# A change to a kernel

A Trainium2 kernel in raw Bass. Each change is traced through the code before it is run; then its result is given, and at the end why.

## The inputs

From the reference program:

~~~python
kernel_name = 'mk_adj_resnorm_d4_adj_128_c7d676'
~~~

The reference program's inputs, by name, type and shape:

~~~text
x: float32 [2708, 128]
adj: float32 [2708, 2708]
L0_gnn_W: float32 [128, 128]
L0_gnn_a: float32 [256, 1]
L1_gnn_W: float32 [128, 128]
L1_gnn_b: float32 [128]
L2_gnn_W: float32 [128, 128]
L2_gnn_a: float32 [64]
L3_gnn_msg_w: float32 [128, 256]
L3_gnn_msg_b: float32 [128]
L3_gnn_upd_w: float32 [128, 256]
L3_gnn_upd_b: float32 [128]
L3_gnn_ln_w: float32 [128]
L3_gnn_ln_b: float32 [128]
~~~

## The kernel

This version passes the check below. Parts that the changes do not touch are left out, as marked.

~~~python
from contextlib import ExitStack
import concourse.bass as bass
from concourse import mybir
F32 = mybir.dt.float32
BF16 = mybir.dt.bfloat16
I32 = mybir.dt.int32
U32 = mybir.dt.uint32
ALU = mybir.AluOpType
ACT = mybir.ActivationFunctionType
AX = mybir.AxisListType
P = 128
D = 128
HEADS, HD = 4, 32
# ... lines 14 to 16 left out
BANK = 512
NB = 22
SEGS = 8
SEG = 340
W2 = D + HEADS
# ... lines 22 to 28 stand in the diff
CAP = 3
EDGE = 2 * 64 + 65
GROUPS2 = [(0, 4), (4, 4), (8, 4), (12, 4), (16, 3), (19, 2), (21, 1)]
# ... lines 32 to 37 left out
O1, O2, O3 = 2 * D + 1, D + HEADS, 3 * D
# ... lines 39 to 45 left out
    def __init__(self, eng, sem, per_call=0, always=None):
        self.eng, self.sem, self.per_call, self.always = eng, sem, per_call, always
# ... lines 48 to 51 left out
    def done(self, instruction, apart=False):
        instruction.then_inc(self.sem, 1)
        self.count += 1
        if apart:
            wait_apart(self.eng, self.always, [(self.sem, self.base + self.count)])
        else:
            self.eng.wait_ge(self.sem, self.base + self.count)
def build(nc, x, xT, adj, adjT, w0, w0T, a0, w1T, b1, w2, w2T, a2, wsT, wdT, msg_b, u1T, u2T, upd_b, ln_w, ln_b, out):
    N = x.shape[0]
    LAST = N - P * (NB - 1)
# ... lines 62 to 73 left out
    with ctx:
        def sb(name, shape, dt=F32, life=ctx):
            return life.enter_context(nc.sbuf_tensor(name, shape, dt))
        def sem(name):
            return ctx.enter_context(nc.semaphore(name))
        def flat(buffer, at, n, w):
            return buffer[:, :, :].rearrange("p a b -> p (a b)")[:, at:at + n * w].rearrange("p (n w) -> p n w", w=w)
        def rn(n):
            return P if n < NB - 1 else LAST
        chunks = [(c, min(BANK, N - c)) for c in range(0, N, BANK)]
        CH = len(chunks)
        def blocks_of(c):
            return list(range(4 * c, min(4 * c + 4, NB)))
        def mm(pe, dst, lhsT, rhs, start, stop):
            return pe.matmul(dst, lhsT, rhs, start=start, stop=stop, skip_group_check=True)
        ident, ones = sb("ident", [P, P]), sb("ones", [P, P])
        others, before = sb("others", [P, P]), sb("before", [P, P])
        owned = sb("owned", [P, NB])
        iota = sb("iota", [P, CAP * P])
# ... lines 93 to 99 stand in the diff
        a0_s, a2_s = sb("a0_s", [P, 1]), sb("a2_s", [P, 2 * HEADS])
        w3c, u2T_s = sb("w3c", [P, 3 * D]), sb("u2T_s", [P, D])
        b1_b, b3_b = sb("b1_b", [P, D]), sb("b3_b", [P, 2 * D])
        lnw_b, lnb_b = sb("lnw_b", [P, D]), sb("lnb_b", [P, D])
        wa_sum, thr = sb("wa_sum", [P, 1]), sb("thr", [P, 1])
        flag = sb("flag", [P, 1], I32)
        X = sb("X", [P, NB, D])
# ... lines 107 to 109 left out
        T8, diag = T9[:, :, 0:TOP], T9[:, :, TOP]
# ... lines 111 to 113 left out
        u3 = sb("u3", [P, NB, 4], BF16)
        w3 = sb("w3", [P, NB, 32], BF16)
        zd = sb("zd", [P, NB, 2])
# ... lines 117 to 121 left out
        dinv = sb("dinv", [P, 2, NB])
# ... lines 123 to 137 left out
        ring = sb("ring", [P, RING, N], life=life)
        binT = sb("binT", [P, 2, N], BF16, life=life)
        rows = sb("rows", [P, ROWS, N], life=life)
        xT_s = sb("xT_s", [P, NB * D], life=life)
# ... lines 142 to 148 left out
        j64 = sb("j64", [P, SEGS * 8], life=life)
        look = sb("look", [P, TOP, SEGS * 8], life=life)
        found = sb("found", [P, TOP], life=life)
# ... lines 152 to 158 stand in the diff
        layer2_life = ExitStack()
        G2 = sb("G2", [P, NB, D], life=layer2_life)
        sum2 = sb("sum2", [P, 2, 4, D], life=layer2_life)
# ... lines 162 to 207 left out
        ps = ctx.enter_context(nc.psum_tensor("ps", [P, 8 * BANK], F32))
        def bank(b, at=0, width=BANK):
            return ps[:, b * BANK + at:b * BANK + at + width]
        acc = ps[:, 6 * BANK:6 * BANK + D]
        trn = ps[:, 6 * BANK + D:6 * BANK + 2 * D]
        prj = ps[:, 7 * BANK:8 * BANK]
        list_bank = ps[:, 6 * BANK + BANK // 2:8 * BANK].rearrange("p (k e) -> p k e", e=BANK // 2)
        threes = [(q, min(3, GP - q)) for q in range(0, GP, 3)]
        def yps(g):
            return ps[:, 3 * g * BANK:3 * g * BANK + GP * D].rearrange("p (q d) -> p q d", d=D)
        def p2ps(c, m):
            at, w = (6 + c % 2) * BANK, D + 2 * HEADS
            return ps[:, at:at + m * w].rearrange("p (q w) -> p q w", w=w)
        s_const = sem("s_const")
        s_w, s_x, s_w2, s_diag, s_xl = sem("s_w"), sem("s_x"), sem("s_w2"), sem("s_diag"), sem("s_xl")
        s_ring = [sem(f"s_ring{b}") for b in range(RING)]
        s_rows = [sem(f"s_rows{b}") for b in range(ROWS)]
        s_later = [sem(f"s_later{b}") for b in range(ROWS)]
        s_n2, s_n3, s_out = sem("s_n2"), sem("s_n3"), [sem("s_out_a"), sem("s_out_b")]
# ... lines 227 to 248 stand in the diff
        s_x2T, s_x2, s_x2c, s_p2, s_yT, s_c1 = sem("s_x2T"), sem("s_x2"), sem("s_x2c"), sem("s_p2"), sem("s_yT"), sem("s_c1")
        g_w, g_wa, g_was, g_wac, g_u, g_uc = sem("g_w"), sem("g_wa"), sem("g_was"), sem("g_wac"), sem("g_u"), sem("g_uc")
        g_in = {l: sem(f"g_in_{l}") for l in (1, 0, 2, 3)}
# ... lines 252 to 264 left out
        def layer1_io(sp, r):
            for h in range(2):
                sp.dma_start(own1_all[:, h::2, :],
                             bass.AP(own1.tensor, rows_of(0, h) * O1, [[O1, P], [PAIR * O1, PAIRS], [1, O1]])).then_inc(s_o1a, 16)
# ... lines 269 to 280 left out
        def layer1_act(act, r):
            for at, m in chunks:
                act.activation(g_xT[:, at:at + m], ps[:, at:at + m], ACT.Copy).then_inc(s_yc, 1)
            for g in range(2):
                act.wait_ge(s_mvg, 2 * r + g + 1)
                act.activation(stdg[:, g * GP:(g + 1) * GP], mvg[:, g * GP:(g + 1) * GP, 1], ACT.Sqrt,
                               bias=eps[:, 0:1]).then_inc(s_sg, 1)
# ... lines 288 to 290 left out
                act.activation(x2T[:, :, :], yps(g), ACT.Copy).then_inc(s_x2c, 1)
                for c, (q, m) in enumerate(threes):
                    act.wait_ge(s_p2, 8 * r + 4 * g + c + 1)
                    src = p2ps(c, m)
                    n = g * GP + q
                    act.activation(n2t[:, n:n + m, :], src[:, :, 0:W2], ACT.Copy)
                    act.activation(o2t[:, n:n + m, D:O2], src[:, :, W2:W2 + HEADS], ACT.Copy).then_inc(s_p2c, 1)
        def layer1_pe(pe, r):
            pe.wait_ge(s_yc, len(chunks) * (r + 1))
# ... lines 300 to 367 left out
        def general_sp(sp):
# ... lines 369 to 373 left out
            def last_two(table, src):
                sp.dma_start(table[N - P + OWN[1]:N, :], src[OWN[1]:P, :]).then_inc(g_last, 16)
            def first(n, it, h):
                sp.dma_start(grows[:, 0, 0:N], adj[bass.ds(rows_of(it, h), P), :]).then_inc(g_in[1], 16)
# ... lines 378 to 385 left out
            sp.dma_start(u1_b[:, :], epem[0].rearrange("n a -> (n a)").partition_broadcast(P)).then_inc(g_w, 16)
            sp.dma_start(cols[:, 1, :], epem[1].rearrange("n a -> (n a)").partition_broadcast(P)).then_inc(g_w, 16)
            def turns(n, l, table, w):
                def one(m, at, K):
                    sp.dma_start(G[:, 0:K, 0:w], table[bass.ds(at, K), :].partition_broadcast(P)).then_inc(g_rows[l], 16)
                    apart(sp, (g_prod[l], m + 1))
                every_turn(sp, n, one)
            def layer0(n, it, h):
                start = rows_of(it, h)
                sp.dma_start(grows[:, 0, 0:N], adj[bass.ds(start, P), :]).then_inc(g_in[0], 16)
                sp.dma_start(cols[:, 0, :], adjT[bass.ds(start, P), :]).then_inc(g_in[0], 16)
                sp.dma_start(xo[:, :], x[bass.ds(start, P), :]).then_inc(g_in[0], 16)
# ... lines 398 to 406 left out
            for c in range(HEADS):
                for h in range(2):
                    sp.dma_start(bass.AP(sj[c].tensor, rows_of(0, h), [[1, OWN[h]], [PAIR, PAIRS], [1, 1]]),
                                 n2t[0:OWN[h], h::2, D + c:D + c + 1], allow_slow_non_contiguous=True).then_inc(g_st[2], 16)
                sp.dma_start(sj[c][N - P + OWN[1]:N, :], n2t[OWN[1]:P, NB - 1, D + c:D + c + 1]).then_inc(g_st[2], 16)
            sp.wait_ge(g_st[2], 16 * 3 * HEADS)
            def layer2(n, it, h):
                start = rows_of(it, h)
                sp.dma_start(cols[:, 0, :], adj[bass.ds(start, P), :]).then_inc(g_in[2], 16)
                sp.dma_start(in2[:, :], own2[bass.ds(start, P), :]).then_inc(g_in[2], 16)
                for c in range(HEADS):
                    sp.dma_start(u1_b[:, :], sj[c].rearrange("n a -> (n a)").partition_broadcast(P)).then_inc(g_sj, 16)
# ... lines 419 to 426 left out
            sp.wait_ge(g_st[2], 16 * 3 * HEADS + 32 * NB)
            sp.wait_ge(g_last, 80)
            def layer3(n, it, h):
                start = rows_of(it, h)
                sp.dma_start(grows[:, 0, 0:N], adj[bass.ds(start, P), :]).then_inc(g_in[3], 16)
                sp.dma_start(in3[:, :], own3[bass.ds(start, P), :]).then_inc(g_in[3], 16)
# ... lines 433 to 439 left out
        def general_act(act):
            for half, u_of in enumerate((u1_b[:, :], cols[:, 1, :])):
                for c, (at, m) in enumerate(chunks):
                    act.wait_ge(g_u, CH * half + c + 1)
                    act.activation(u_of[:, at:at + m], ps[:, at:at + m], ACT.Copy).then_inc(g_uc, 1)
            def layer0(n, it, h):
                act.wait_ge(g_dve[0], step(n, DVE0, "scores"))
                act.activation(grows[:, 1, 0:N], grows[:, 1, 0:N], ACT.Exp, bias=gnmx[:, 0:1], accum_out=Z[:, 0:1]).then_inc(g_act[0], 1)
                act.wait_ge(g_dve[0], step(n, DVE0, "stats"))
                act.activation(gstd[:, 1:2], dsum[:, :], ACT.Sqrt)
                act.activation(gstd[:, 0:1], gmv[:, 1:2], ACT.Sqrt, bias=eps[:, 0:1]).then_inc(g_act[0], 1)
                act.wait_ge(g_pe[0], step(n, PE0, "trn"))
                act.activation(xTb[:, :], trn, ACT.Copy).then_inc(g_act[0], 1)
# ... lines 453 to 455 left out
            def layer2(n, it, h):
# ... lines 457 to 461 left out
                act.activation(gstd[:, 0:1], gmv[:, 1:2], ACT.Sqrt, bias=eps[:, 0:1]).then_inc(g_act[2], 1)
                act.wait_ge(g_pe[2], step(n, PE2, "trn"))
                act.activation(xTb[:, :], trn, ACT.Copy).then_inc(g_act[2], 1)
            every_block(act, layer2)
            def layer3(n, it, h):
# ... lines 467 to 471 left out
                act.activation(xTb[:, :], acc, ACT.Copy).then_inc(g_act[3], 1)
                act.wait_ge(g_dve[3], step(n, DVE3, "nf"))
                act.activation(t2[:, :], t[:, :], ACT.Gelu).then_inc(g_act[3], 1)
                for name in ("stats", "stats2"):
                    act.wait_ge(g_dve[3], step(n, DVE3, name))
                    act.activation(gstd[:, 0:1], gmv[:, 1:2], ACT.Sqrt, bias=eps[:, 0:1]).then_inc(g_act[3], 1)
            every_block(act, layer3)
        def general_pe(pe):
            pe.wait_ge(g_w, 48)
            mm(pe, ps[:, 0:2], w0T_s[:, :], a0g[:, :], True, True).then_inc(g_wa, 1)
            pe.wait_ge(g_wac, 2)
            for half in range(2):
                for c, (at, m) in enumerate(chunks):
                    if half:
                        pe.wait_ge(g_uc, c + 1)
                    mm(pe, ps[:, at:at + m], wag[:, half, :], g_xT[:, at:at + m], True, True).then_inc(g_u, 1)
# ... lines 488 to 499 left out
            def layer0(n, it, h):
# ... lines 501 to 503 left out
                pe.transpose(trn, o1[:, 0:D], ident[:, :]).then_inc(g_pe[0], 1)
                pe.wait_ge(g_act[0], step(n, ACT0, "xTb"))
                mm(pe, prj[:, 0:D], xTb[:, :], w1T_s[:, :], True, True).then_inc(g_pe[0], 1)
# ... lines 507 to 512 left out
            def layer2(n, it, h):
                pe.wait_ge(g_dve[2], head_step(n, HEADS - 1, 3))
                sums(n, 2, False)
                pe.wait_ge(g_dve[2], step(n, DVE2, "normal"))
                pe.transpose(trn, o3[:, 0:D], ident[:, :]).then_inc(g_pe[2], 1)
                pe.wait_ge(g_act[2], step(n, ACT2, "xTb"))
                mm(pe, prj[:, 0:3 * D], xTb[:, :], w3c[:, :], True, True).then_inc(g_pe[2], 1)
            every_block(pe, layer2)
            def layer3(n, it, h):
# ... lines 522 to 524 left out
                mm(pe, prj[:, 0:D], xTb[:, :], u2T_s[:, :], True, True).then_inc(g_pe[3], 1)
            every_block(pe, layer3)
        def general_dve(dve):
            dve.wait_ge(g_wa, 1)
            dve.memset(zero[:, :], 0.0).then_inc(g_was, 1)
            dve.tensor_copy(wa1[:, :], ps[:, 0:2]).then_inc(g_was, 1)
            dve.wait_ge(g_was, 2)
            for half in range(2):
                dve.tensor_scalar(wag[:, half, :], ones[:, :], wa1[:, half:half + 1], None, ALU.mult).then_inc(g_wac, 1)
# ... lines 534 to 596 left out
            dve.wait_ge(g_st[2], 16 * 3 * HEADS)
            d2 = Steps(dve, g_dve[2], DVE2["table"], s_const)
            def layer2(n, it, h):
# ... lines 600 to 604 left out
                for c in range(HEADS):
                    dve.wait_ge(g_sj, n * (16 * HEADS) + 16 * (c + 1))
# ... lines 607 to 626 left out
                dve.wait_ge(g_st[2], n * 32 + (16 * 3 * HEADS + 32))
# ... lines 628 to 659 left out
        def in_first(j):
            return 16 * (j // RING + 1)
# ... lines 662 to 673 left out
        def own_columns(n):
            return slice(n * P, n * P + rn(n))
# ... lines 676 to 683 left out
        def _(sp):
# ... lines 685 to 687 left out
            sp.dma_start(xT_s[:, 0:N], xT).then_inc(s_x, 16)
            def load_ring(j):
                sp.dma_start(ring[0:rn(j), j % RING, :], adjT[j * P:j * P + rn(j), :]).then_inc(s_ring[j % RING], 16)
            def load_rows(n):
                if n >= ROWS:
                    sp.wait_ge(v_row, n - ROWS + 1)
                sp.dma_start(rows[0:rn(n), n % ROWS, :], adj[n * P:n * P + rn(n), :]).then_inc(s_rows[n % ROWS], 16)
# ... lines 695 to 715 stand in the diff
                sp.wait_ge(p_l1, j - RING + 1)
                sp.wait_ge(c_neg, j - RING + 1)
                load_ring(j)
            for c in range(CH):
                blocks = blocks_of(c)
                sp.wait_ge(c_pr, c + 1)
                full = [n for n in blocks if n < NB - 1]
                sp.dma_start(bass.AP(near2f.tensor, blocks[0] * P * D, [[D, P], [P * D, len(full)], [1, D]]),
                             hwu[:, blocks[0]:blocks[0] + len(full), 0:D]).then_inc(s_n2, 16)
                if NB - 1 in blocks:
                    sp.dma_start(near2f[P * (NB - 1):N, :], hwu[0:LAST, NB - 1, 0:D]).then_inc(s_n2, 16)
            for g, (first, count) in enumerate(GROUPS2):
                sp.wait_ge(c_d, g + 1)
                if first < NB - 1:
                    sp.dma_start(bass.AP(near3.tensor, first * P * D, [[D, P], [P * D, count], [1, D]]),
                                 pd3[:, first:first + count, 0:D]).then_inc(s_n3, 16)
                else:
                    sp.dma_start(near3[P * (NB - 1):N, :], pd3[0:LAST, NB - 1, 0:D]).then_inc(s_n3, 16)
# ... lines 734 to 741 left out
        @block.gpsimd
        def _(pool):
            pool.memset(ident[:, :], 0.0).then_inc(k_set, 1)
# ... lines 745 to 751 stand in the diff
                      allow_small_or_imprecise_dtypes=True).then_inc(k_set, 1)
            pool.iota(offs[:, :], pattern=[[SEG, SEGS], [0, 8]], base=0, channel_multiplier=0,
                      allow_small_or_imprecise_dtypes=True).then_inc(k_set, 1)
            pool.iota(ecol[:, :], pattern=[[P, CAP]], base=1, channel_multiplier=1,
                      allow_small_or_imprecise_dtypes=True).then_inc(k_set, 1)
            pool.iota(rowid[:, :], pattern=[[P, NB]], base=0, channel_multiplier=1,
                      allow_small_or_imprecise_dtypes=True).then_inc(k_set, 1)
            pool.wait_ge(v_set, 1)
            pool.iota(edges[:, 0:NB:2, EDGE - 1], pattern=[[0, NG3]], base=0, channel_multiplier=1,
# ... lines 761 to 767 stand in the diff
                               pattern=[[-1, P]], channel_multiplier=1).then_inc(k_set, 1)
            pool.affine_select(out=before[:, :], in_=before[:, :], compare_op=ALU.is_gt, fill=0.0, base=0,
                               pattern=[[1, P]], channel_multiplier=-1).then_inc(k_set, 1)
            for h, blocks in ((0, owned[:, 0:NB:2]), (1, owned[:, 1:NB - 1:2])):
                pool.affine_select(out=blocks, in_=blocks, compare_op=ALU.is_gt, fill=0.0, base=OWN[h],
                                   pattern=[[0, PAIRS - h]], channel_multiplier=-1).then_inc(k_set, 1)
            def all_begun(so_far):
                if so_far:
                    pool.wait_ge(o_g, so_far)
# ... lines 777 to 789 stand in the diff
                    pool.wait_ge(v_pos, n + 1)
                elif n + ROWS < NB:
                    pool.wait_ge(v_row, n + 1)
                    pool.dma_start(rows[0:rn(n + ROWS), n % ROWS, :],
                                   adj[(n + ROWS) * P:(n + ROWS) * P + rn(n + ROWS), :]).then_inc(s_later[n % ROWS], 16)
                    pool.wait_ge(v_pos, n + 1)
                else:
                    pool.wait_ge(v_pos, n + 1)
                lk = Steps(pool, o_look)
# ... lines 799 to 807 left out
                pool.tensor_copy(IX[0:r, n, :], found[0:r, :]).then_inc(o_ix, 1)
# ... lines 809 to 827 left out
                    all_begun(NB + (2 * TOP + CAP) * g + CAP + TOP * (n % 2))
                    for k in range(TOP):
                        gather(G3[0:rn(n), n % QUEUE3, k, :], near3[:, :], IX[0:rn(n), n, k:k + 1], s_g[n % QUEUE3])
# ... lines 831 to 846 stand in the diff
                m, r = (3, P) if g < 7 else (1, LAST)
# ... lines 848 to 866 stand in the diff
            act.wait_ge(s_xl, 32)
            def scale_hw(p):
                j = NB - 1 - p
                act.activation(hwu[0:rn(j), j, 0:D], hwu[0:rn(j), j, 0:D], ACT.Copy, scale=wts[0:rn(j), 0, j:j + 1]).then_inc(c_hws, 1)
            def sign0(p):
                j = NB - 1 - p
                act.wait_ge(s_ring[j % RING], in_layer0(j))
                if p >= 2:
                    act.wait_ge(p_z, p - 1)
                act.activation(binT[0:rn(j), p % 2, :], ring[0:rn(j), j % RING, :], ACT.Sign).then_inc(c_sg, 1)
# ... lines 877 to 882 left out
            def acc_copy(past, c, func):
# ... lines 884 to 887 left out
                act.activation(accT[:, c % 2, 0:m], ps[:, at:at + m], func).then_inc(c_acc, 1)
            def deviations(past, c):
                b = blocks_of(c)
                act.wait_ge(v_mv, past + c + 1)
                act.activation(std[:, b[0]:b[-1] + 1], mv[:, b[0]:b[-1] + 1, 1], ACT.Sqrt, bias=eps[:, 0:1]).then_inc(c_std, 1)
            def normal(past, c):
                act.wait_ge(v_nm, past + c + 1)
                for q, n in enumerate(blocks_of(c)):
                    last = act.activation(X[0:rn(n), n, :], tt[0:rn(n), c % 2, q, :], ACT.Identity, bias=nmr[0:rn(n), n:n + 1],
                                          scale=rstd[0:rn(n), n:n + 1])
                last.then_inc(c_x, 1)
            def transposed_copy(past, c, free, per_chunk):
# ... lines 900 to 902 left out
                m = chunks[c][1]
                act.activation(xcT[:, c % 2, 0:m], bank(c, 0, m), ACT.Copy).then_inc(c_xT, 1)
            def projected1(c):
# ... lines 906 to 912 stand in the diff
                    act.wait_ge(p_z, NB)
                    act.activation(zsb[:, 0, :], bank(6), ACT.Copy).then_inc(c_zs, 1)
# ... lines 915 to 921 stand in the diff
                    projected1(s - 4)
                if 0 <= s - 2 < CH:
                    deviations(0, s - 2)
                    normal(0, s - 2)
# ... lines 926 to 931 stand in the diff
                act.activation(binT[0:rn(j), j % 2, :], ring[0:rn(j), j % RING, :], ACT.Relu, scale=-1.0,
                               accum_out=negs[0:rn(j), j:j + 1]).then_inc(c_neg, 1)
            def projected2(c):
# ... lines 935 to 937 left out
                last = act.activation(hwu[:, full[0]:full[-1] + 1, 0:D],
                                      bank(6 + c % 2, 0, len(full) * D).rearrange("p (q w) -> p q w", w=D), ACT.Copy)
                if NB - 1 in b:
                    last = act.activation(hwu[0:LAST, NB - 1, 0:D], bank(6 + c % 2, len(full) * D, D)[0:LAST, :], ACT.Copy)
# ... lines 942 to 952 left out
            def deviations2(g):
# ... lines 954 to 956 left out
                act.activation(std[:, b], mv[:, b, 1], ACT.Sqrt, bias=eps[:, 0:1]).then_inc(c_std, 1)
            deviations2(0)
            for g, (first, count) in enumerate(GROUPS2):
# ... lines 960 to 962 left out
                act.activation(x3T[:, :, :].rearrange("p n d -> p (n d)")[:, first * P:first * P + m], bank(2 + g % 2, 0, m),
                               ACT.Copy).then_inc(c_xT, 1)
# ... lines 965 to 967 left out
                act.activation(pd3[0:r, b, 0:D], bank(g % 2, 0, count * D)[0:r, :].rearrange("p (q w) -> p q w", w=D),
                               ACT.Copy).then_inc(c_d, 1)
# ... lines 970 to 978 left out
            def aggregated(g):
# ... lines 980 to 982 left out
                act.activation(aggS[:, g % 2, 0:P + rn(2 * g + 1)], bank(5, 0, P + rn(2 * g + 1)), ACT.Copy).then_inc(c_aggS, 1)
# ... lines 984 to 988 left out
            def deviations3(g):
                for k in range(2):
                    act.wait_ge(v_mv, 2 * CH + len(GROUPS2) + 2 * g + k + 1)
                    act.activation(std[:, 2 * g:2 * g + 2], mv[:, 2 * g:2 * g + 2, 1], ACT.Sqrt, bias=eps[:, 0:1]).then_inc(c_std, 1)
# ... lines 993 to 1005 left out
        def _(pe):
            pe.wait_ge(s_w, 16 * 3)
            mm(pe, bank(6, 0, 1), w0T_s[:, :], a0_s[:, :], True, True).then_inc(p_wa, 1)
            pe.wait_ge(v_wa, 1)
            pe.wait_ge(s_x, 16)
            for g in range(8):
                if g >= 2:
                    pe.wait_ge(c_hw, g - 1)
# ... lines 1014 to 1039 stand in the diff
            mm(pe, bank(7, P, 2), ones[0:2, :], gm[0:2, 0:2], True, True).then_inc(p_gm, 1)
            def share0(j, c):
                at, m = chunks[c]
                return mm(pe, ps[:, at:at + m], hwu[0:rn(j), j, 0:D], ring[0:rn(j), j % RING, at:at + m], j == NB - 1, j == 0)
            def weight_sums(p):
                j = NB - 1 - p
                pe.wait_ge(c_sg, NB + p + 1)
                for c, (at, m) in enumerate(chunks):
                    to, b = quarter(c)
                    last = mm(pe, bank(b, 0, m)[to, :], w3[0:rn(j), j, :], binT[0:rn(j), p % 2, at:at + m], p == 0, p == NB - 1)
                last.then_inc(p_z, 1)
            issued = 0
            for p in range(MAIN0):
                j = NB - 1 - p
                pe.wait_ge(c_hws, p + 1)
                pe.wait_ge(s_ring[j % RING], in_layer0(j))
# ... lines 1056 to 1058 left out
                if p == 0:
                    pe.wait_ge(v_w3, 1)
# ... lines 1061 to 1063 left out
            def tail0(c):
                for j in range(TAIL - 1, -1, -1):
                    if c == 0:
                        pe.wait_ge(c_hws, NB - j)
                        pe.wait_ge(s_ring[j % RING], in_layer0(j))
# ... lines 1069 to 1094 left out
            def shares1_until(k):
                pe.wait_ge(c_hw1, k + 1)
# ... lines 1097 to 1103 left out
            for s in range(SLOTS):
                if s < CH:
                    tail0(s)
# ... lines 1107 to 1116 stand in the diff
                        q = 2 if b < 2 else 1
                        last = mm(pe, bank(7, 16, 8).rearrange("p (q b) -> p b q", b=4)[:, b, 0:q], zsb[0:64, 1, b * P:(b + 1) * P],
                                  selz[0:64, 0:q], True, True)
                    last.then_inc(p_sum, 1)
# ... lines 1121 to 1125 left out
                    project1(s - 3)
                if 0 <= s - 4 < CH - 1:
                    shares1_until(s - 4)
# ... lines 1129 to 1134 stand in the diff
            def tail1(c):
                for j in range(MAIN1, NB):
                    if c == 0:
                        pe.wait_ge(s_ring[j % RING], in_layer1(j))
                    last = share1(j, c)
                last.then_inc(p_tail, 1)
            def project2(c):
# ... lines 1142 to 1144 left out
                for q, n in enumerate(blocks_of(c)):
                    last = mm(pe, bank(6 + c % 2, q * D, D)[0:rn(n), :], xcT[:, c % 2, q * P:q * P + rn(n)], w2c[:, 0:D], True, True)
# ... lines 1147 to 1159 left out
            mm(pe, bank(7, NB, NB), ones[:, :], rank[:, 1, :], True, True).then_inc(p_rank, 1)
# ... lines 1161 to 1221 left out
            def aggregate(n):
                r = rn(n)
                pe.wait_ge(v_agg, n + 1)
                mm(pe, bank(5, n % 2 * P, r), agg[0:r, n % 2, :], ident[0:r, 0:r], False, n % 2 == 1).then_inc(p_agg, 1)
# ... lines 1226 to 1254 left out
            mm(pe, prj[:, 0:1], ones[:, :], bads[:, :], True, True).then_inc(s_bad, 1)
# ... lines 1256 to 1259 left out
        def _(dve):
            few = Steps(dve, v_few)
            dve.memset(a2_s[:, :], 0.0)
            dve.memset(ones[:, :], 1.0)
# ... lines 1264 to 1267 left out
            dve.memset(selz[:, :], 0.0)
            dve.memset(zsb[:, :, :], 0.0)
# ... lines 1270 to 1275 stand in the diff
            dve.memset(bad[:, :], 0.0)
            dve.memset(zd[:, NB - 1, :], 0.0)
            dve.memset(dinv[:, :, :], 0.0).then_inc(v_set, 1)
            dve.wait_ge(v_set, 1)
            for q in range(4):
                dve.memset(selz[32 * q:32 * q + 32, q:q + 1], 1.0)
            dve.memset(T8[:, NB - 1, 0:1], 1.0).then_inc(v_set, 1)
# ... lines 1283 to 1291 stand in the diff
            few.done(dve.tensor_copy(u3[:, :, 1], uf[:, 0, :]))
            few.done(dve.tensor_tensor(uf[:, 1, :], uf[:, 0, :], u3[:, :, 1], ALU.subtract))
            dve.tensor_copy(u3[:, :, 2], uf[:, 1, :]).then_inc(v_u3, 1)
# ... lines 1295 to 1299 left out
            def extract_segment(n, s):
                if s == 0:
# ... lines 1302 to 1305 left out
                    own = rows[0:rn(n), n % ROWS, own_columns(n)]
# ... lines 1307 to 1310 left out
            def extract_rest(n):
                r = rn(n)
                V, places8 = V64[0:r, n % 2, :], pos8[0:r, n % 2, :]
                places_of(n, SEGS - 1).then_inc(v_row, 1)
# ... lines 1315 to 1320 stand in the diff
                dve.tensor_copy(posf[0:r, n, :], places8).then_inc(v_pos, 1)
            def extract(first, last):
                for piece in range(first, last):
# ... lines 1324 to 1330 left out
            dve.wait_ge(p_w2a, 1)
            dve.tensor_copy(w2c[:, D:D + 2 * HEADS], bank(7, 0, 2 * HEADS)).then_inc(v_w2a, 1)
            dve.tensor_reduce(wa_sum[:, :], bank(7, 0, 2 * HEADS), AX.X, ALU.add, apply_absolute_value=True).then_inc(v_w2a, 1)
# ... lines 1334 to 1347 stand in the diff
            dve.wait_ge(p_gm, 1)
            dve.tensor_reduce(gm[0:2, 2:3], bank(7, 0, P)[0:2, :], AX.X, ALU.max).then_inc(v_e, 1)
            dve.wait_ge(v_e, 2)
            dve.tensor_scalar(gm[0:2, 0:2], ident[0:2, 0:2], gm[0:2, 2:3], None, ALU.mult).then_inc(v_e, 1)
            dve.wait_ge(p_gm, 2)
            dve.tensor_scalar(nmx0[:, :], bank(7, P, 1), -1.0, None, ALU.mult).then_inc(v_e, 1)
            dve.tensor_copy(gsum[:, :], bank(7, P, 2))
            dve.wait_ge(c_w, 1)
            few.done(dve.tensor_copy(w3[:, :, 0], wts[:, 0, :]))
            few.done(dve.tensor_tensor(wts[:, 1, :], wts[:, 0, :], w3[:, :, 0], ALU.subtract))
            few.done(dve.tensor_copy(w3[:, :, 1], wts[:, 1, :]))
            few.done(dve.tensor_tensor(wts[:, 2, :], wts[:, 1, :], w3[:, :, 1], ALU.subtract))
# ... lines 1360 to 1368 stand in the diff
                few.done(last)
                for q, n in enumerate(blocks_of(c)):
                    last = dve.bn_aggr(mv[0:rn(n), n, :], st6[0:rn(n), q, :])
                last.then_inc(v_mv, 1)
            def scales(past, c):
                b = slice(blocks_of(c)[0], blocks_of(c)[-1] + 1)
                dve.wait_ge(c_std, past + c + 1)
                few.done(dve.reciprocal(rstd[:, b], std[:, b]))
                dve.scalar_tensor_tensor(out=nmr[:, b], in0=mv[:, b, 0], scalar=-1.0, in1=rstd[:, b], op0=ALU.mult,
# ... lines 1378 to 1384 stand in the diff
                dve.wait_ge(p_t, c + 1)
                if c >= 2:
                    dve.wait_ge(c_x, c - 1)
                for q, n in enumerate(blocks_of(c)):
                    r = rn(n)
                    last = dve.scalar_tensor_tensor(out=tt[0:r, c % 2, q, :], in0=bank(c, q * D, D)[0:r, :], scalar=rz0[0:r, 1, n:n + 1],
                                                    in1=X[0:r, n, :], op0=ALU.mult, op1=ALU.add)
                few.done(last)
                stats(c)
                scales(0, c)
# ... lines 1395 to 1404 stand in the diff
                if c >= 2:
                    dve.wait_ge(c_x, CH + c - 1)
                for q, n in enumerate(blocks_of(c)):
                    r = rn(n)
                    last = dve.scalar_tensor_tensor(out=tt[0:r, c % 2, q, :], in0=bank(c, q * D, D)[0:r, :], scalar=dinv[0:r, 1, n:n + 1],
                                                    in1=X[0:r, n, :], op0=ALU.mult, op1=ALU.add)
# ... lines 1411 to 1413 left out
            dve.wait_ge(v_pos, NB)
            past8 = edges[:, :, SEGS * 8:2 * SEGS * 8]
            few.done(dve.tensor_scalar(more[:, 0, :, :], past8, 0.0, None, ALU.is_gt))
            few.done(dve.tensor_tensor_scan(more[:, 1, :, :].rearrange("p n k -> p (n k)"),
                                           ones[:, 0:1].broadcast_to([P, NB * SEGS * 8]),
# ... lines 1419 to 1422 left out
            dve.wait_ge(s_diag, 32)
            dve.wait_ge(o_ix, NB)
# ... lines 1425 to 1500 left out
            def update(g):
                b = slice(2 * g, 2 * g + 2)
                dve.wait_ge(c_h, g + 1)
                dve.tensor_tensor(t3[:, :, :], hh[:, :, :], X[:, b, :], ALU.add).then_inc(v_h, 1)
# ... lines 1505 to 1519 left out
            def checks():
# ... lines 1521 to 1537 left out
                dve.tensor_reduce(bads[:, :], bad[:, :], AX.X, ALU.add).then_inc(s_bad, 1)
# ... lines 1539 to 1554 left out
            def aggregate(n):
# ... lines 1556 to 1560 left out
                dve.tensor_reduce(agg[0:r, n % 2, :], at.rearrange("p k d -> p d k"), AX.X, ALU.add).then_inc(v_agg, 1)
# ... lines 1562 to 1594 left out
    D = a["x"].shape[1]
# ... lines 1596 to 1614 left out
~~~

## The check

Each version is built for the chip and then run in the instruction-level simulator with its race detector on. The run must end, and the outputs must be finite and agree with the reference within bounds. A version can fail by a data race, a semaphore race, a deadlock, NaN or inf, wrong values, a read of memory that it has not written, or a refusal by the build. The simulator fills memory that was never written with NaN and refuses most reads of bytes that still belong to an earlier tile.

## Change 1, to the kernel above

~~~diff
--- before.py
+++ after.py
@@ -22,7 +22,8 @@
 RING = 8
 ROWS = 2
 EARLY = 4
-AHEAD = 13
+AHEAD = 15
+LATE = 13
 TAIL = 7
 TAIL1 = 6
 TOP = 8
@@ -93,7 +94,7 @@
         places = sb("places", [P, SEGS * 8])
         offs = sb("offs", [P, SEGS * 8])
         ecol = sb("ecol", [P, CAP])
-        sel, selz = sb("sel", [4, 2]), sb("selz", [P, 4])
+        selz = sb("selz", [P, 4])
         eps = sb("eps", [P, 1])
         w0T_s, w0a, w1T_s = sb("w0T_s", [P, D]), sb("w0a", [P, D + 1]), sb("w1T_s", [P, D])
         w2c = sb("w2c", [P, D + 2 * HEADS])
@@ -152,7 +153,6 @@
         life.close()
         hw1 = xT_s[:, :].rearrange("p (n d) -> p n d", d=D)
         w2T_s = accT[:, 0, 0:D]
-        S = X[:, :, :].rearrange("p n d -> p (n d)")
         life = ExitStack()
         pd3 = sb("pd3", [P, NB, 2 * D], life=life)
         x3T = sb("x3T", [P, NB, P], life=life)
@@ -227,22 +227,22 @@
         s_g = [sem(f"s_g{b}") for b in range(8)]
         s_go = [sem("s_go_a"), sem("s_go_b")]
         k_set = sem("k_set")
-        (p_wa, p_hw, p_e, p_eT, p_ecol, p_gm, p_w2a) = (sem("p_wa"), sem("p_hw"), sem("p_e"), sem("p_eT"), sem("p_ecol"),
+        (p_wa, p_hw, p_e, p_ecol, p_gm, p_w2a) = (sem("p_wa"), sem("p_hw"), sem("p_e"), sem("p_ecol"),
                                                               sem("p_gm"), sem("p_w2a"))
         p_l0, p_z, p_sum, p_hw1, p_l1 = sem("p_l0"), sem("p_z"), sem("p_sum"), sem("p_hw1"), sem("p_l1")
         p_tail, p_t, p_xT, p_pr = sem("p_tail"), sem("p_t"), sem("p_xT"), sem("p_pr")
         p_rank, p_list, p_d = sem("p_rank"), sem("p_list"), sem("p_d")
         p_agg, p_opre, p_sums, p_nf = sem("p_agg"), sem("p_opre"), sem("p_sums"), sem("p_nf")
-        c_hw, c_sg, c_eT, c_w, c_hws, c_zs = sem("c_hw"), sem("c_sg"), sem("c_eT"), sem("c_w"), sem("c_hws"), sem("c_zs")
+        c_hw, c_sg, c_w, c_hws, c_zs = sem("c_hw"), sem("c_sg"), sem("c_w"), sem("c_hws"), sem("c_zs")
         c_acc, c_std, c_x, c_xT, c_hw1, c_pr = sem("c_acc"), sem("c_std"), sem("c_x"), sem("c_xT"), sem("c_hw1"), sem("c_pr")
         c_neg, c_dinv, c_d = sem("c_neg"), sem("c_dinv"), sem("c_d")
         c_msg, c_msgo, c_aggS, c_h = sem("c_msg"), sem("c_msgo"), sem("c_aggS"), sem("c_h")
-        v_few, v_set, v_wa, v_u3, v_w2a, v_eT, v_e, v_w3 = (sem("v_few"), sem("v_set"), sem("v_wa"), sem("v_u3"), sem("v_w2a"),
-                                                            sem("v_eT"), sem("v_e"), sem("v_w3"))
+        v_few, v_set, v_wa, v_u3, v_w2a, v_e, v_w3 = (sem("v_few"), sem("v_set"), sem("v_wa"), sem("v_u3"), sem("v_w2a"),
+                                                      sem("v_e"), sem("v_w3"))
         v_max, v_row, v_pos, v_rs, v_mv, v_nm = sem("v_max"), sem("v_row"), sem("v_pos"), sem("v_rs"), sem("v_mv"), sem("v_nm")
         v_rank, v_M, v_list, v_A, v_win, v_x3 = sem("v_rank"), sem("v_M"), sem("v_list"), sem("v_A"), sem("v_win"), sem("v_x3")
         v_h, v_out, v_s, v_pre, v_agg = sem("v_h"), sem("v_out"), sem("v_s"), sem("v_pre"), sem("v_agg")
-        o_S, o_look, o_ix, o_g = sem("o_S"), sem("o_look"), sem("o_ix"), sem("o_g")
+        o_look, o_ix, o_g = sem("o_look"), sem("o_ix"), sem("o_g")
         s_bad, s_flag = sem("s_bad"), sem("s_flag")
         s_o1a, s_p2c, s_st2, s_st2o, s_yc, s_mvg, s_sg = (sem("s_o1a"), sem("s_p2c"), sem("s_st2"), sem("s_st2o"), sem("s_yc"),
                                                           sem("s_mvg"), sem("s_sg"))
@@ -695,21 +695,21 @@
             for j in range(NB):
                 if j >= RING:
                     sp.wait_ge(c_sg, j - RING + 1)
-                    sp.wait_ge(o_S, j - RING + 2)
                 load_ring(j)
                 if j in (1, 4, 9, 13):
                     load_rows((1, 4, 9, 13).index(j))
-                if j == RING - 1:
+                if j == NB - 8:
                     sp.wait_ge(c_hw, 8)
                     sp.dma_start(bass.AP(near0.tensor, 0, [[D, P], [P * D, NB - 1], [1, D]]), hwu[:, 0:NB - 1, 0:D]).then_inc(s_xl, 16)
                     sp.dma_start(near0[P * (NB - 1):N, :], hwu[0:LAST, NB - 1, 0:D]).then_inc(s_xl, 16)
+            sp.dma_start(diag[:, 0:NB - 1], bass.AP(adj.tensor, 0, [[N + 1, P], [P * (N + 1), NB - 1], [1, 1]]),
+                         allow_slow_non_contiguous=True).then_inc(s_diag, 16)
+            sp.dma_start(diag[0:LAST, NB - 1:NB], bass.AP(adj.tensor, P * (NB - 1) * (N + 1), [[N + 1, LAST], [1, 1]]),
+                         allow_slow_non_contiguous=True).then_inc(s_diag, 16)
             for p in range(NB - RING):
                 sp.wait_ge(p_l0, p + 1)
                 sp.wait_ge(c_sg, NB + p + 1)
-                if p < RING:
-                    sp.wait_ge(o_S, NB - RING + p + 2)
                 load_ring(NB - RING - 1 - p)
-            sp.wait_ge(p_sum, 1)
             sp.dma_start(X[:, 0:NB - 1, :], bass.AP(x.tensor, 0, [[D, P], [P * D, NB - 1], [1, D]])).then_inc(s_xl, 16)
             sp.dma_start(X[0:LAST, NB - 1, :], x[P * (NB - 1):N, :]).then_inc(s_xl, 16)
             for j in range(RING, NB):
@@ -745,7 +745,6 @@
             pool.memset(others[:, :], 1.0).then_inc(k_set, 1)
             pool.memset(before[:, :], 1.0).then_inc(k_set, 1)
             pool.memset(owned[:, :], 1.0).then_inc(k_set, 1)
-            pool.memset(S, 0.0).then_inc(k_set, 1)
             pool.iota(iota[:, :], pattern=[[1, CAP * P]], base=0, channel_multiplier=0,
                       allow_small_or_imprecise_dtypes=True).then_inc(k_set, 1)
             pool.iota(places[:, :], pattern=[[1, SEGS * 8]], base=0, channel_multiplier=0,
@@ -761,7 +760,7 @@
                       allow_small_or_imprecise_dtypes=True).then_inc(k_set, 1)
             pool.iota(edges[:, 1:NB:2, EDGE - 1], pattern=[[0, NG3]], base=P, channel_multiplier=1,
                       allow_small_or_imprecise_dtypes=True).then_inc(k_set, 1)
-            pool.wait_ge(k_set, 12)
+            pool.wait_ge(k_set, 11)
             pool.affine_select(out=others[:, :], in_=others[:, :], compare_op=ALU.not_equal, fill=0.0, base=0,
                                pattern=[[-1, P]], channel_multiplier=1).then_inc(k_set, 1)
             pool.affine_select(out=ident[:, :], in_=ident[:, :], compare_op=ALU.not_equal, fill=1.0, base=0,
@@ -777,13 +776,17 @@
             def gather(dst, table, index, signal):
                 pool.indirect_dma_start(out=dst, out_offset=None, in_=table,
                                         in_offset=bass.IndirectOffsetOnAxis(ap=index, axis=0), engine_sem=o_g).then_inc(signal, 16)
-            half = NB - RING
-            pool.memset(found[:, :], 0.0).then_inc(o_S, 1)
-            for k in range(NB):
-                j = k if k < half else NB - 1 - (k - half)
-                pool.wait_ge(s_ring[j % RING], in_first(j))
-                pool.wait_ge(o_S, k + 1)
-                pool.tensor_tensor(S[0:rn(j), 0:N], S[0:rn(j), 0:N], ring[0:rn(j), j % RING, :], ALU.add).then_inc(o_S, 1)
+            for dst, src in [(w2c[:, 0:D], w2), (w2T_s, w2T), (w1T_s[:, :], w1T), (w3c[:, 0:D], wdT),
+                             (w3c[:, D:2 * D], wsT), (w3c[:, 2 * D:3 * D], u1T), (u2T_s[:, :], u2T),
+                             (b1_b[:, :], b1.partition_broadcast(P)), (b3_b[:, 0:D], msg_b.partition_broadcast(P)),
+                             (b3_b[:, D:2 * D], upd_b.partition_broadcast(P)),
+                             (lnw_b[:, :], ln_w.partition_broadcast(P)), (lnb_b[:, :], ln_b.partition_broadcast(P))]:
+                pool.dma_start(dst, src).then_inc(s_w2, 16)
+            for c in range(2):
+                for g in range(HEADS):
+                    pool.dma_start(a2_s[HD * g:HD * g + HD, HEADS * c + g:HEADS * c + g + 1],
+                                   a2[HD * c:HD * c + HD].rearrange("(d a) -> d a", a=1)).then_inc(s_w2, 16)
+            pool.memset(found[:, :], 0.0)
             for n in range(NB):
                 r = rn(n)
                 if n + ROWS < EARLY:
@@ -831,16 +834,6 @@
         @block.scalar
         def _(act):
             act.wait_ge(v_set, 1)
-            for dst, src in [(w1T_s[:, :], w1T), (w2c[:, 0:D], w2), (w2T_s, w2T), (w3c[:, 0:D], wdT),
-                             (w3c[:, D:2 * D], wsT), (w3c[:, 2 * D:3 * D], u1T), (u2T_s[:, :], u2T),
-                             (b1_b[:, :], b1.partition_broadcast(P)), (b3_b[:, 0:D], msg_b.partition_broadcast(P)),
-                             (b3_b[:, D:2 * D], upd_b.partition_broadcast(P)),
-                             (lnw_b[:, :], ln_w.partition_broadcast(P)), (lnb_b[:, :], ln_b.partition_broadcast(P))]:
-                act.dma_start(dst, src).then_inc(s_w2, 16)
-            for c in range(2):
-                for g in range(HEADS):
-                    act.dma_start(a2_s[HD * g:HD * g + HD, HEADS * c + g:HEADS * c + g + 1],
-                                  a2[HD * c:HD * c + HD].rearrange("(d a) -> d a", a=1)).then_inc(s_w2, 16)
             for g in range(8):
                 act.wait_ge(p_hw, g + 1)
                 n = 3 * g
@@ -848,19 +841,10 @@
                 act.activation(hwu[0:r, n:n + m, 0:D + 1], bank(6 + g % 2, 0, m * (D + 1))[0:r, :].rearrange("p (q w) -> p q w", w=D + 1),
                                ACT.Copy).then_inc(c_hw, 1)
             for j in range(NB):
-                if j == 2:
-                    act.dma_start(diag[:, 0:NB - 1], bass.AP(adj.tensor, 0, [[N + 1, P], [P * (N + 1), NB - 1], [1, 1]]),
-                                  allow_slow_non_contiguous=True).then_inc(s_diag, 16)
-                    act.dma_start(diag[0:LAST, NB - 1:NB], bass.AP(adj.tensor, P * (NB - 1) * (N + 1), [[N + 1, LAST], [1, 1]]),
-                                  allow_slow_non_contiguous=True).then_inc(s_diag, 16)
                 act.wait_ge(s_ring[j % RING], in_first(j))
                 if j >= 2:
                     act.wait_ge(p_e, j - 1)
                 act.activation(binT[0:rn(j), j % 2, :], ring[0:rn(j), j % RING, :], ACT.Sign).then_inc(c_sg, 1)
-            for c in range(0, CH, 2):
-                at, m = chunks[c]
-                act.wait_ge(p_eT, c + 1)
-                act.activation(xT_s[0:4, at:at + m], ps[0:4, at:at + m], ACT.Copy).then_inc(c_eT, 1)
             act.wait_ge(v_e, 4)
             act.activation(wts[:, 0, :], ee[:, 0, :], ACT.Exp, bias=nmx0[:, 0:1]).then_inc(c_w, 1)
             act.wait_ge(c_w, 1)
@@ -906,7 +890,16 @@
                 act.wait_ge(p_hw1, c + 1)
                 act.wait_ge(v_rs, 2)
                 for q, n in enumerate(blocks_of(c)):
-                    last = act.activation(hw1[0:rn(n), n, :], bank(c, q * D, D)[0:rn(n), :], ACT.Copy, scale=dinv[0:rn(n), 1, n:n + 1])
+                    scale = dinv[0:rn(n), 1, n:n + 1] if n < AHEAD else 1.0
+                    last = act.activation(hw1[0:rn(n), n, :], bank(c, q * D, D)[0:rn(n), :], ACT.Copy, scale=scale)
+                last.then_inc(c_hw1, 1)
+            def scaled_late():
+                act.wait_ge(v_rs, 3)
+                act.activation(dinv[:, 0, AHEAD:NB], dinv[:, 0, AHEAD:NB], ACT.Sqrt, bias=ones[:, 0:1]).then_inc(c_dinv, 1)
+                act.wait_ge(v_rs, 4)
+                act.wait_ge(c_hw1, CH)
+                for n in range(AHEAD, NB):
+                    last = act.activation(hw1[0:rn(n), n, :], hw1[0:rn(n), n, :], ACT.Copy, scale=dinv[0:rn(n), 1, n:n + 1])
                 last.then_inc(c_hw1, 1)
             for s in range(SLOTS):
                 if s == 0:
@@ -915,7 +908,7 @@
                     act.activation(zsb[0:32, 1, :], bank(7)[0:32, :], ACT.Copy).then_inc(c_zs, 1)
                     act.activation(zsb[32:64, 1, 0:chunks[5][1]], bank(7, 0, chunks[5][1])[32:64, :], ACT.Copy).then_inc(c_zs, 1)
                     act.wait_ge(v_rs, 1)
-                    act.activation(dinv[:, 0, :], dinv[:, 0, :], ACT.Sqrt, bias=ones[:, 0:1]).then_inc(c_dinv, 1)
+                    act.activation(dinv[:, 0, 0:AHEAD], dinv[:, 0, 0:AHEAD], ACT.Sqrt, bias=ones[:, 0:1]).then_inc(c_dinv, 1)
                 if 0 <= s - 3 < CH:
                     transposed_copy(0, s - 3, p_hw1, 1)
                 if 0 <= s - 4 < CH:
@@ -926,6 +919,8 @@
                 if s < CH:
                     acc_copy(0, s, ACT.Copy)
             for j in range(NB):
+                if j == LATE:
+                    scaled_late()
                 act.wait_ge(s_ring[j % RING], in_layer1(j))
                 if j >= 2:
                     act.wait_ge(c_neg, j - 1)
@@ -1014,26 +1009,21 @@
                 for q, n in enumerate(range(3 * g, min(3 * g + 3, NB))):
                     last = mm(pe, bank(6 + g % 2, q * (D + 1), D + 1)[0:rn(n), :], xT_s[:, own_columns(n)], w0a[:, :], True, True)
                 last.then_inc(p_hw, 1)
+            pe.wait_ge(v_set, 1)
+            zeros = w3[:, 0:4, :].rearrange("p n w -> p (n w)")
+            mm(pe, bank(0, 0, 4 * NB), zeros, zeros[:, 0:4 * NB], True, False)
             pe.wait_ge(v_u3, 1)
             for j in range(NB):
                 pe.wait_ge(c_sg, j + 1)
-                for c, (at, m) in enumerate(chunks):
-                    last = mm(pe, ps[0:4, at:at + m], u3[0:rn(j), j, :], binT[0:rn(j), j % 2, at:at + m], j == 0, j == NB - 1)
-                    if j == NB - 1:
-                        last.then_inc(p_eT, 1)
-                if j < NB - 1:
-                    last.then_inc(p_e, 1)
+                for i in range(NB):
+                    last = mm(pe, bank(0, 4 * i, 4)[0:rn(i), :], binT[0:rn(j), j % 2, i * P:i * P + rn(i)], u3[0:rn(j), j, :], False, j == NB - 1)
+                last.then_inc(p_e if j < NB - 1 else p_ecol, 1)
                 if j == 8:
                     pe.wait_ge(s_w2, 16 * 20)
                     mm(pe, bank(7, 0, 2 * HEADS), w2T_s, a2_s[:, :], True, True).then_inc(p_w2a, 1)
                     pe.wait_ge(v_w2a, 2)
                     mm(pe, bank(7, 8, 1), ones[:, :], wa_sum[:, :], True, True).then_inc(p_w2a, 1)
-            pe.wait_ge(c_eT, CH // 2)
-            pe.wait_ge(v_eT, CH // 2)
-            for n in range(NB):
-                last = mm(pe, bank(6, 2 * n, 2)[0:rn(n), :], xT_s[0:4, own_columns(n)], sel[:, :], True, True)
-            last.then_inc(p_ecol, 1)
-            pe.wait_ge(k_set, 17)
+            pe.wait_ge(k_set, 16)
             pe.wait_ge(v_e, 1)
             mm(pe, bank(7, 0, P)[0:2, :], emx[:, :], ident[:, :], True, True).then_inc(p_gm, 1)
             pe.wait_ge(v_e, 3)
@@ -1107,10 +1097,6 @@
                 if s == 0:
                     assert issued == NB
                     pe.wait_ge(c_zs, 3)
-                    pe.wait_ge(o_S, NB + 1)
-                    for n in range(NB):
-                        last = mm(pe, bank(6, n, 1)[0:rn(n), :], S[:, own_columns(n)], ones[:, 0:1], True, True)
-                    last.then_inc(p_sum, 1)
                     for b in range(4):
                         mm(pe, bank(7, 0, 16).rearrange("p (q b) -> p b q", b=4)[:, b, :], zsb[:, 0, b * P:(b + 1) * P], selz[:, :],
                            True, True)
@@ -1129,6 +1115,8 @@
             shares1_until(CH - 1)
             for j in range(RING, MAIN1):
                 pe.wait_ge(s_ring[j % RING], in_layer1(j))
+                if j == AHEAD:
+                    pe.wait_ge(c_hw1, CH + 1)
                 for c in range(CH):
                     last = share1(j, c)
                 last.then_inc(p_l1, 1)
@@ -1270,6 +1258,7 @@
             dve.memset(w3[:, :, :], 0.0)
             dve.memset(u3[:, :, 3], 1.0)
             dve.memset(hwu[:, NB - 1, :], 0.0)
+            dve.memset(X[:, NB - 1, :], 0.0)
             dve.memset(negs[:, :], 0.0)
             dve.memset(cnt[:, :], 0.0)
             dve.memset(mv[:, :, :], 0.0)
@@ -1283,9 +1272,7 @@
             dve.wait_ge(p_wa, 1)
             dve.wait_ge(s_w, 48)
             dve.tensor_copy(w0a[:, D:D + 1], bank(6, 0, 1)).then_inc(v_wa, 1)
-            dve.wait_ge(k_set, 17)
-            dve.tensor_reduce(sel[:, 0:1], ident[0:4, 0:3], AX.X, ALU.add)
-            dve.tensor_copy(sel[:, 1:2], ident[0:4, 3:4])
+            dve.wait_ge(k_set, 16)
             dve.wait_ge(c_hw, 8)
             few.done(dve.tensor_copy(u3[:, :, 0], hwu[:, :, D]))
             few.done(dve.tensor_tensor(uf[:, 0, :], hwu[:, :, D], u3[:, :, 0], ALU.subtract))
@@ -1315,6 +1302,7 @@
                 few.done(dve.max(T8[0:r, n, :], V))
                 dve.scalar_tensor_tensor(out=j64[0:r, :], in0=V, scalar=0.0, in1=ones[0:r, 0:SEGS * 8], op0=ALU.is_gt, op1=ALU.mult,
                                          accum_out=cnt[0:r, n:n + 1])
+                dve.tensor_reduce(dinv[0:r, 0, n:n + 1], V, AX.X, ALU.add)
                 few.done(dve.max_index(places8, T8[0:r, n, :], V))
                 dve.match_replace(edges[0:r, n, SEGS * 8:2 * SEGS * 8], T8[0:r, n, :], V, 0.0)
                 dve.tensor_tensor(edges[0:r, n, 0:SEGS * 8], I64[0:r, n % 2, :], offs[0:r, :], ALU.add)
@@ -1334,14 +1322,13 @@
             dve.wait_ge(p_w2a, 2)
             dve.tensor_scalar(thr[:, :], bank(7, 8, 1), 24 * HD ** -0.5 * 1e-9, 5e-7, ALU.mult, ALU.add)
             extract(BLOCK, EARLY * BLOCK)
-            for c in range(1, CH, 2):
-                at, m = chunks[c]
-                dve.wait_ge(p_eT, c + 1)
-                dve.tensor_copy(xT_s[0:4, at:at + m], ps[0:4, at:at + m]).then_inc(v_eT, 1)
             dve.wait_ge(p_ecol, 1)
-            dve.tensor_copy(zd[:, 0:NB - 1, :], bank(6, 0, 2 * (NB - 1)).rearrange("p (n w) -> p n w", w=2))
-            few.done(dve.tensor_copy(zd[:, NB - 1, 0:1], bank(6, 0, 1)))
-            few.done(dve.tensor_copy(zd[0:LAST, NB - 1, :], bank(6, 2 * (NB - 1), 2)[0:LAST, :]))
+            quads = bank(0, 0, 4 * NB).rearrange("p (n w) -> p n w", w=4)
+            dve.tensor_reduce(zd[:, 0:NB - 1, 0], quads[:, 0:NB - 1, 0:3], AX.X, ALU.add)
+            few.done(dve.tensor_reduce(zd[:, NB - 1:NB, 0], quads[:, 0:1, 0:3], AX.X, ALU.add))
+            dve.tensor_copy(zd[:, 0:NB - 1, 1], quads[:, 0:NB - 1, 3])
+            dve.tensor_copy(zd[0:LAST, NB - 1, 1:2], quads[0:LAST, NB - 1, 3:4])
+            few.done(dve.tensor_reduce(zd[0:LAST, NB - 1:NB, 0], quads[0:LAST, NB - 1:NB, 0:3], AX.X, ALU.add))
             few.done(dve.scalar_tensor_tensor(out=ee[:, 0, :], in0=zd[:, :, 0], scalar=SLOPE, in1=zd[:, :, 0], op0=ALU.mult, op1=ALU.max))
             few.done(dve.tensor_scalar(ee[:, 1, :], ee[:, 0, :], -1.0, None, ALU.mult))
             dve.tensor_reduce(emx[:, :], ee[:, :, :], AX.X, ALU.max).then_inc(v_e, 1)
@@ -1360,9 +1347,14 @@
             dve.tensor_copy(w3[:, :, 2], wts[:, 2, :]).then_inc(v_w3, 1)
             at0 = AHEAD * BLOCK
             extract(EARLY * BLOCK, at0)
-            dve.wait_ge(p_sum, 1)
-            dve.tensor_copy(dinv[:, 0, 0:NB - 1], bank(6, 0, NB - 1))
-            dve.tensor_copy(dinv[0:LAST, 0, NB - 1:NB], bank(6, NB - 1, 1)[0:LAST, :]).then_inc(v_rs, 1)
+            def row_sums(blocks):
+                dve.tensor_tensor(dinv[:, 0, blocks], dinv[:, 0, blocks], diag[:, blocks], ALU.add).then_inc(v_rs, 1)
+            def row_scales(blocks, k):
+                dve.wait_ge(c_dinv, k)
+                dve.reciprocal(dinv[:, 1, blocks], dinv[:, 0, blocks]).then_inc(v_rs, 1)
+            dve.wait_ge(s_diag, 32)
+            dve.wait_ge(v_pos, AHEAD)
+            row_sums(slice(0, AHEAD))
             def stats(c):
                 for q, n in enumerate(blocks_of(c)):
                     last = dve.bn_stats(st6[0:rn(n), q, :], tt[0:rn(n), c % 2, q, :])
@@ -1378,7 +1370,7 @@
                                          op1=ALU.mult).then_inc(v_nm, 1)
             def after_layer0(c):
                 if c == 0:
-                    dve.wait_ge(p_sum, 2)
+                    dve.wait_ge(p_sum, 1)
                     few.done(dve.tensor_scalar(rz0[:, 0, :], bank(7, 0, NB), 1e-30, None, ALU.max))
                     few.done(dve.reciprocal(rz0[:, 1, :], rz0[:, 0, :]))
                     dve.wait_ge(s_xl, 64)
@@ -1395,10 +1387,12 @@
             for c in range(CH):
                 after_layer0(c)
                 if c == 0:
-                    dve.wait_ge(c_dinv, 1)
-                    dve.reciprocal(dinv[:, 1, :], dinv[:, 0, :]).then_inc(v_rs, 1)
+                    row_scales(slice(0, AHEAD), 1)
                 extract(at0 + 3 * c, at0 + 3 * c + 3)
             extract(at0 + 3 * CH, NB * BLOCK)
+            dve.wait_ge(v_pos, NB)
+            row_sums(slice(AHEAD, NB))
+            row_scales(slice(AHEAD, NB), 2)
             def after_layer1(c):
                 dve.wait_ge(p_t, CH + c + 1)
                 dve.wait_ge(c_x, CH)
~~~

### Trace

1. The diff, hunk by hunk.
- Constants: AHEAD 13 becomes 15, and LATE = 13 is new.
- Buffers: `sel` and the view `S` of `X` go.
- Semaphores: p_eT, c_eT, v_eT and o_S go.
- SP: the o_S waits and `p_sum` wait go, the near0 stores move to j = 14, and the diag loads arrive here.
- Pool: the S memset goes, k_set targets drop by one, the S sum is replaced by 20 weight DMAs, and the `found` memset loses its increment.
- ACT: the weight and diag DMAs and the eT copies go. `projected1` scales only n < 15, and `scaled_late` is new.
- PE: layer-0 scores accumulate in bank 0, columns 0 to 87. The S matmuls go, and j = 15 waits for c_hw1.
- DVE: `X[:, NB-1]` memset, per-block sums into `dinv`, new reads of bank 0, and split row sums and scales.

2. Does k_set reach its targets? The memsets of ident, others, before and owned give 4. Iota, places, offs, ecol and rowid give 9, and the two edges iotas give 11, matching `wait_ge(k_set, 11)`. Three affine selects plus two on owned give 16. Both shown waits ask for 16.

3. Do the weights arrive in order? The Pool list has 12 DMAs plus 2 × 4, so 20 × 16 = 320, which PE awaits at j == 8. The a2_s writes follow a DVE memset; Pool has passed `wait_ge(v_set, 1)`, whose increment is on a later DVE memset. No cast is involved, so any queue may issue them. PE at j = 8 needs c_sg 9 and ring load 8, which SP issues before `load_rows(2)` at j = 9, so there is no cycle with v_row.

4. Is bank 0 accumulation sound? `mm(pe, bank(0, 0, 4 * NB), zeros, zeros[:, 0:4 * NB], True, False)` writes 128 partitions × 88 columns. The operands are bf16 `w3`, zeroed before the v_set increment that PE awaits. The Trainium skill (PSUM page) says `first_mm` clears the bits of the bank and then sets those written; later matmuls without it accumulate. All 484 products use start False, so no group clears another. For i = 21 only LAST partitions are written. w3 is rewritten by DVE only after c_w, far behind these reads.

5. Who reads bank 0, and when is it reused? DVE waits `p_ecol` 1, incremented by the last product of j = 21. PE then touches bank 7 only, until share0, which waits c_hws 1, behind c_w, v_e 4 and the DVE reads. No access meets another in the bank. zd padding: column 21 is filled from quads block 0 on all partitions, `few.done` orders that, and then 0:LAST is overwritten.

6. Is `binT` safe? At j = 2 ACT waits p_e 1; at j = 21 it waits p_e 20. The sum of p_e stops at 21, and slot 1's last reader raises p_ecol. Layer-0 signs follow v_e 4, which follows p_ecol.

7. Ring and X. Pool no longer reads the ring, so c_sg alone guards first-pass loads. The second pass keeps p_l0 and c_sg. Without the p_sum wait, X loads follow p_l0 14 and c_sg 36; S no longer lives in X. The memset of `X[:, NB-1]` precedes them through v_set, ACT and c_sg. The s_xl wait of 32 on ACT precedes its layer-0 signs, so X increments cannot meet it; near0 has read hwu before scaling.

8. Is the new row sum the old one? S summed columns of adjT, giving full rows of adj. Now `tensor_reduce(dinv[0:r, 0, n:n + 1], V, ...)` adds 64 segment maxima per row, with diag added separately. Rows with more than eight entries in a segment would be short, but such rows also break the lists of layer 3; the guard that selects the general path lies in omitted `checks`. V is read, not altered, since match_replace writes to edges.

9. Are the split sums ordered? at0 is 15 blocks, so v_pos 15 covers blocks 0 to 14, and each reduce precedes its v_pos increment on DVE. The sequence is v_rs 1, ACT sqrt on 0:15, c_dinv 1, reciprocal, v_rs 2. DVE later writes dinv columns 15 and up: disjoint. Late: v_pos 22, v_rs 3, c_dinv 2, v_rs 4. Each semaphore has one incrementing engine, so no foreign increment can meet a wait.

10. Does padding of diag hold written bytes? `row_sums(slice(AHEAD, NB))` reads `diag[:, 21]` on all 128 partitions, while the DMA fills only 0:LAST. A memset of T9 could stand in omitted lines 1264 to 1267. `dve.memset(T8[:, NB - 1, 0:1], 1.0)` placed after a v_set wait, beside the rewrite of zeroed selz, fits an earlier fill of that column. The deciding line is left out, so this remains the open risk. Diag loads follow v_set through c_sg, and DVE waits s_diag 32.

11. Can layer 1 read unscaled hw1 or hang? MAIN1 = 22 − 6 = 16, so the PE loop runs 8 to 15, and j = 15 waits c_hw1 7. The tail 16 to 21 comes after. The earlier shares end where this loop starts, at 8, so they use scaled blocks. ACT at j = 13 waits v_rs 3, which needs only extraction and finished layer-0 work; Pool and DVE feed that without ACT's neg loop. Ring 15 needs p_l1 8 and c_neg 8, both available before j = 13. No cycle appears.

12. p_sum and `found`. With the S matmuls gone, p_sum reaches 1 where DVE now waits 1; PE enters bank 7 only after c_zs 3. The `found` memset has no increment, but it precedes the lookup Steps on Pool, which wait after each instruction. The first lookup lines are left out.

13. The riskiest new access is the full-partition read of `diag[:, 21]`, supported only by an omitted initialisation whose neighbour suggests it exists. The risk to shared hw1 closes by `pe.wait_ge(c_hw1, CH + 1)`. No printed line leads to a failure, so a pass is expected.

Verdict before the run: it passes the check (chance of passing: 77 in 100).

### Result

The version passed the check.

## Why change 1 passed

A near version read memory that it had not written, or went out of bounds:

~~~text
RuntimeError: Attempt to read data for sbuf tensor X (id: 32) accessed memory that's partially uninitialized
~~~

From that version to this one:

~~~diff
--- before.py
+++ after.py
@@ -1259,4 +1259,5 @@
             dve.memset(u3[:, :, 3], 1.0)
             dve.memset(hwu[:, NB - 1, :], 0.0)
+            dve.memset(X[:, NB - 1, :], 0.0)
             dve.memset(negs[:, :], 0.0)
             dve.memset(cnt[:, :], 0.0)
~~~

The easiest break is the padding of `X`: block NB-1, partitions from LAST up. Before the change, `S` was a view of all of `X`, so `pool.memset(S, 0.0)` also wrote those bytes. Both lines are removed.

The remaining printed writers stop at LAST. The load fills `X[0:LAST, NB - 1, :]`, and ACT's `normal` writes `X[0:rn(n), n, :]`. A printed reader takes all 128 partitions: `dve.tensor_tensor(t3[:, :, :], hh[:, :, :], X[:, b, :], ALU.add)` with `b = slice(2 * g, 2 * g + 2)`, which at g = 10 covers block 21.

The near version lacks only `dve.memset(X[:, NB - 1, :], 0.0)`, and its run reports that a read of tensor `X` touched partially uninitialized memory. The message names no instruction, so `update` is the likely reader. The deciding rule is the checker's: a `tensor_tensor` such as this one may not read memory never written.

The new memset is also ordered before the load that overwrites part of it. It stands before DVE's `v_set` increment, ACT starts with `act.wait_ge(v_set, 1)`, and SP waits on ACT's `c_sg` before it loads `X`.

The trace in hindsight. The outcome was right, but the main risk was only partly reached. Step 7 decided what matters: it orders the `X` memset before the load and notes that S no longer lives in `X`. It never says that the removed S memset had been the only printed fill of the padding, nor who reads it.

Step 13 names "the full-partition read of `diag[:, 21]`" as the riskiest new access and does not mention the padding of `X`. The read of that padding is not new, but the near run shows that it fails once the new memset is left out.

The other counts hold on recount, among them 11 and 16 for `k_set`, 320 for `s_w2`, 484 products, and 14 and 36 before the X loads.

Step 10 guessed at an omitted initialisation of `diag`. Steps 8, 11 and 12 leaned on left-out `checks`, share and lookup lines. The pass settles these doubts for the simulated inputs only; the chip was not run.

To carry over. When a change removes a buffer view together with its whole-buffer memset, list the full-partition readers of the underlying tensor, and check that the partial last block still has a writer for its padding, ordered before the partial load.
